# A change to a kernel

A Trainium2 kernel in raw Bass for eight cores. Each change is traced through the code before it is run; then its result is given, and at the end why.

## The inputs

From the reference program:

~~~python
kernel_name = 'mk_prb_d1_jaxref_1024_1404c6'
def setup_inputs(seed: int = 0):
    np.random.seed(seed)
    _w = jnp.asarray
    def _L0_attn_setup():
        import jax, jax.numpy as jnp
        import numpy as np
        D_MODEL = 1024
        N_HEADS = 16
        D_LATENT = 256
        HEAD_DIM = D_MODEL // N_HEADS
        def apply_rope(x):
            B, T, H, D = x.shape
            inv_freq = 1.0 / 10000.0 ** (jnp.arange(0, D, 2, dtype=jnp.float32) / D)
            t = jnp.arange(T, dtype=jnp.float32)
            freqs = t[:, None] * inv_freq[None, :]
            sin_f = jnp.sin(freqs)[None, :, None, :]
            cos_f = jnp.cos(freqs)[None, :, None, :]
            x1, x2 = jnp.split(x, 2, axis=-1)
            return jnp.concatenate([x1 * cos_f - x2 * sin_f, x1 * sin_f + x2 * cos_f], axis=-1)
        key = jax.random.key(seed)
        ks = jax.random.split(key, 10)
        B, T = (4, 4096)
        s = lambda fan_in: 1.0 / np.sqrt(fan_in)
        return {'x': jax.random.normal(ks[0], (B, T, D_MODEL), dtype=jnp.float32), 'Wq': jax.random.normal(ks[1], (D_MODEL, D_MODEL), dtype=jnp.float32) * s(D_MODEL), 'bq': jnp.zeros((D_MODEL,), jnp.float32), 'Wdown': jax.random.normal(ks[2], (D_MODEL, D_LATENT), dtype=jnp.float32) * s(D_MODEL), 'bdown': jnp.zeros((D_LATENT,), jnp.float32), 'Wup': jax.random.normal(ks[3], (D_LATENT, 2 * D_MODEL), dtype=jnp.float32) * s(D_LATENT), 'bup': jnp.zeros((2 * D_MODEL,), jnp.float32), 'Wout': jax.random.normal(ks[4], (D_MODEL, D_MODEL), dtype=jnp.float32) * s(D_MODEL), 'bout': jnp.zeros((D_MODEL,), jnp.float32)}
    _L0_attn_in = _L0_attn_setup()
    def _L0_ffn_setup():
        import jax, jax.numpy as jnp
        import numpy as np
        B, S, D, E = (2, 2048, 1024, 8)
        key = jax.random.key(seed)
        ks = jax.random.split(key, 5)
        x = jax.random.normal(ks[0], (B, S, D), dtype=jnp.float32)
        router_w = jax.random.normal(ks[1], (E, D), dtype=jnp.float32) * 0.02
        router_b = jnp.zeros((E,), dtype=jnp.float32)
        expert_w = jax.random.normal(ks[2], (E, D, D), dtype=jnp.float32) * 0.02
        expert_b = jnp.zeros((E, D), dtype=jnp.float32)
        return {'x': x, 'router_w': router_w, 'router_b': router_b, 'expert_w': expert_w, 'expert_b': expert_b}
    _L0_ffn_in = _L0_ffn_setup()
    _d = {
        "L0_attn_x": _L0_attn_in["x"],
        "L0_attn_Wq": _L0_attn_in["Wq"],
        "L0_attn_bq": _L0_attn_in["bq"],
        "L0_attn_Wdown": _L0_attn_in["Wdown"],
        "L0_attn_bdown": _L0_attn_in["bdown"],
        "L0_attn_Wup": _L0_attn_in["Wup"],
        "L0_attn_bup": _L0_attn_in["bup"],
        "L0_attn_Wout": _L0_attn_in["Wout"],
        "L0_attn_bout": _L0_attn_in["bout"],
        "L0_ffn_router_w": _L0_ffn_in["router_w"],
        "L0_ffn_router_b": _L0_ffn_in["router_b"],
        "L0_ffn_expert_w": _L0_ffn_in["expert_w"],
        "L0_ffn_expert_b": _L0_ffn_in["expert_b"],
    }
    _x0 = _d["L0_attn_x"]
    _d["L0_attn_x"] = jax.random.normal(jax.random.fold_in(jax.random.key(seed), 1), (8, 4096, 1024), dtype=_x0.dtype)
    del _x0
    return _d
~~~

## The kernel

This version passes the check below. Parts that the changes do not touch are left out, as marked.

~~~python
import numpy as np
import concourse.bass as bass
import concourse.mybir as mybir
from concourse.bass_utils import run_bass_kernel_spmd
F32 = mybir.dt.float32
BF16 = mybir.dt.bfloat16
I32 = mybir.dt.int32
AF = mybir.ActivationFunctionType
ALU = mybir.AluOpType
AX = mybir.AxisListType
NCORES = 8
T_ALL = 4096
TOK = 256
NT = T_ALL // TOK
NTILE = 39
EROWS = 4096
TABROWS = 8 * EROWS + 128
def build_core():
    nc = bass.Bass("TRN2", target_bir_lowering=False)
    def din(name, shape, dt=F32):
        return nc.dram_tensor(name, shape, dt, kind="ExternalInput").ap()
    x_d = din("x", [T_ALL, 1024])
# ... lines 23 to 33 left out
    out_d = nc.dram_tensor("out", [T_ALL + 256, 1024], F32, kind="ExternalOutput").ap()
    xs_d = nc.dram_tensor("xs", [T_ALL + 1, 1024], BF16).ap()
    tab_d = nc.dram_tensor("tab", [TABROWS, 2], I32).ap()
    EXP0 = 16512
    cur = [EXP0 + 8 * 16384]
    def at(name, shape, dt, offset):
        return nc.alloc_sbuf_tensor_at(name, shape, dt, offset=offset)
    def new(name, shape, dt):
        n = 1
        for s in shape[1:]:
            n *= s
        n *= 2 if dt == BF16 else 4
        o = cur[0]
        cur[0] += (n + 31) // 32 * 32
        assert cur[0] <= 229368, cur[0]
        return at(name, shape, dt, o)
    def hi(c):
        return EXP0 + 8192 * c + 4096
# ... lines 52 to 130 left out
    par39 = new("par39", [128, NTILE], F32)
    idf = new("idf", [128, NTILE], F32)
    gate = new("gate", [128, NTILE], F32)
    idxg = new("idxg", [128, NTILE], I32)
    idxs = new("idxs", [128, NTILE], I32)
# ... lines 136 to 148 left out
    NG = 6
# ... lines 150 to 153 left out
    mrow = new("mrow", [64, 256], I32)
    midf = at("midf", [64, 128], F32, M0 + 1280)
    mgf = at("mgf", [64, 128], F32, M0 + 1792)
    X2O = sf_off(nc, x2b[0])
    yb = [at("y%d" % b, [128, 1024], F32, X2O + 4096 * b) for b in range(4)]
# ... lines 159 to 161 left out
    with ExitStack() as st:
        e = st.enter_context
        ps = e(nc.psum_tensor("ps", [128, 4096], F32))
        ps_bf = ps[:].bitcast(BF16)
        def sem(n):
            return e(nc.semaphore(n))
# ... lines 168 to 212 left out
        a_ava = sem("a_ava")
        a_avb = sem("a_avb")
        a_apply = sem("a_apply")
        a_v = sem("a_v")
        a_rp = sem("a_rp")
        a_exp = sem("a_exp")
        a_vst = sem("a_vst")
        a_gexp = sem("a_gexp")
        a_gx = sem("a_gx")
        v_const = sem("v_const")
        v_rw = sem("v_rw")
        v_stats = sem("v_stats")
        v_negb = sem("v_negb")
        v_ght = sem("v_ght")
        v_q = sem("v_q")
        v_k = sem("v_k")
        v_xt = sem("v_xt")
        v_sub = sem("v_sub")
        v_pt = sem("v_pt")
        v_lg = sem("v_lg")
        v_oh = sem("v_oh")
        v_slot = sem("v_slot")
        v_op = sem("v_op")
        v_tab = sem("v_tab")
        v_meta = sem("v_meta")
        v_idx = sem("v_idx")
        v_y = sem("v_y")
        block = e(nc.Block())
        def re(a, pat, **kw):
            return a.rearrange(pat, **kw)
        def bank(b, n=512):
            return ps[:, 512 * b:512 * b + n]
        LG0 = 7 * 512 + 256
        RK0 = 7 * 512 + 272
        TOT0 = 7 * 512 + 288
        GT0 = 2 * 6 * 512
        GTL = 2 * 5 * 512
        XTB = [0, 4]
        RPB = [2, 6]
        def blocks(t):
            return re(t[:], "p (s c t) -> p s c t", s=7, c=8)
        @block.gpsimd
        def _(gpsimd):
            def iota(out, pat, base=0, cm=0):
                return gpsimd.iota(out, pat, base=base, channel_multiplier=cm,
                                   allow_small_or_imprecise_dtypes=True)
            def wload(dst, src, s):
                gpsimd.dma_start(out=dst, in_=src).then_inc(s, 16)
            iota(icol[:], [[0, 1]], cm=1)
            iota(irow[:], [[1, 128]])
            iota(c32[:], [[32, 4], [1, 8]])
            iota(jm[:], [[0, 4], [1, 2], [0, 16]])
            iota(je[:], [[-1, 2], [0, 16]], base=1)
            iota(w8[:], [[0, 2], [-1, 8]], base=8)
            iota(base[:], [[EROWS, 8]])
            iota(dif8[:], [[1, 8], [-1, 8]])
            iota(iota39[:], [[1, NTILE]])
            iota(i128[:], [[128, 32]])
            iota(pr8[:, 0:40], [[0, 20], [128, 2]])
            gpsimd.iota(re(meta[:], "p (c two) -> p c two", two=2)[:, :, 0],
                        [[128, 32]], base=0, channel_multiplier=1)
            fl = re(fill[:], "p (j two) -> p j two", two=2)
            gpsimd.memset(fill[:], 0)
            gpsimd.drain()
            gpsimd.iota(fl[:, :, 0], [[0, 2], [1, 128]], base=T_ALL,
                        channel_multiplier=0)
            gpsimd.drain().then_inc(g_const, 1)
            wload(wdn[:], wdn_d, d_wdn)
            for b in range(4):
                wload(wq[b][:], wq_d[b], d_wq[b])
            wload(wk[:], wk_d, d_wk)
            wload(wv[:], wv_d, d_wv)
            gpsimd.wait_ge(d_xv, 32)
            for r in range(2):
                wload(wo[:, 4096 * r:4096 * r + 4096], wo_d[r], d_wo)
            gpsimd.wait_ge(v_const, 1)
            wload(exb9[0:8, :], exb_d, d_exb)
            wload(exb9[8:9, :], bo_d, d_exb)
            def elo(c):
                wload(wx[c][:, 0:2048], exw_d[c][:, 0:2048], d_elo)
            def ehi(c):
                wload(wx[c][:, 2048:4096], exw_d[c][:, 2048:4096], d_ehi)
            def scatter(i):
                gpsimd.wait_ge(v_slot, i + 1)
                for g in range(2):
                    c = 2 * i + g
                    gpsimd.indirect_dma_start(
                        out=tab_d[:, :],
                        out_offset=bass.IndirectOffsetOnAxis(ap=sloti[:, c:c + 1], axis=0),
                        in_=meta[:, 2 * c:2 * c + 2], in_offset=None).then_inc(d_scat, 16)
            def gather(j):
                dst = xga[j] if j < 2 else xg[(j - 2) % NG]
                s = d_ga[j] if j < 2 else d_g[(j - 2) % NG]
                gpsimd.indirect_dma_start(
                    out=dst[:], out_offset=None, in_=xs_d[:, :],
                    in_offset=bass.IndirectOffsetOnAxis(ap=idxg[:, j:j + 1], axis=0),
                ).then_inc(s, 16)
# ... lines 310 to 359 left out
            for j in range(NTILE):
                if j >= 2 and j + NG < NTILE:
                    gpsimd.wait_ge(p_gx, j + 1)
                    gather(j + NG)
# ... lines 364 to 377 left out
        def _(vector):
# ... lines 379 to 411 left out
            def stats_half(i, g):
                if g == 0:
                    vector.wait_ge(d_x[i % 4], 32 * (i // 4 + 1))
                for s in range(2):
                    vector.bn_stats(out=stats[:, 12 * g + 6 * s:12 * g + 6 * s + 6],
                                    in_=xb[i % 4][g][:, 512 * s:512 * s + 512])
            def stats_aggr():
                vector.drain()
                for g in range(2):
                    vector.bn_aggr(out=mv[:, 2 * g:2 * g + 2],
                                   in_=stats[:, 12 * g:12 * g + 12])
                vector.drain().then_inc(v_stats, 1)
            def neg_mean(i):
                vector.wait_ge(a_rstd, i + 1)
                vector.scalar_tensor_tensor(
                    out=negb[:], in0=re(mv[:], "p (g two) -> p g two", two=2)[:, :, 0],
                    scalar=-1.0, in1=rinv[:], op0=ALU.mult,
                    op1=ALU.mult).then_inc(v_negb, 1)
            def xnt_evac(i):
                for g in range(2):
                    vector.wait_ge(p_xt, 2 * i + g + 1)
                    o = 1024 * (XTB[i == 1] + g)
                    vector.tensor_copy(
                        out=re(xnT[:], "p (k t) -> p k t", k=8)[:, :, 128 * g:128 * g + 128],
                        in_=re(ps_bf[:, o:o + 1024],
                               "p (k t) -> p k t", k=8)).then_inc(v_xt, 1)
            def routing1(i):
                l3 = re(lg[:], "p (g e) -> p g e", g=2)
                v3 = re(val[:], "p (g e) -> p g e", g=2)
                vector.wait_ge(p_lg, i + 1)
                tt(out=l3, in0=re(ps[:, LG0:LG0 + 16], "p (g e) -> p g e", g=2),
                   in1=rinv[:].unsqueeze(2).broadcast_to([128, 2, 8]), op=ALU.mult)
                vector.drain()
# ... lines 445 to 459 left out
                vector.drain().then_inc(v_oh, 1)
            def routing2(i):
                t3 = re(t1[:], "p (g e) -> p g e", g=2)
                o3 = re(oh[:], "p (g e) -> p g e", g=2)
                gate = re(meta_f, "p (c two) -> p c two", two=2)[:, 2 * i:2 * i + 2, 1]
                vector.wait_ge(p_rk, i + 1)
                tt(out=t3, in0=re(ps[:, RK0:RK0 + 16], "p (g e) -> p g e", g=2),
                   in1=base[:].unsqueeze(1).broadcast_to([128, 2, 8]), op=ALU.add)
                vector.wait_ge(a_gexp, i + 1)
                vector.tensor_reduce(out=den[:], in_=re(gex[:], "p (g e) -> p g e", g=2),
                                     axis=AX.X, op=ALU.add)
                vector.drain()
                tt(out=t3, in0=t3, in1=o3, op=ALU.mult)
                vector.reciprocal(out=gate, in_=den[:])
                tt(out=base[:], in0=base[:], in1=ps[:, TOT0:TOT0 + 8], op=ALU.add)
                vector.drain()
                vector.tensor_reduce(out=slotf[:], in_=t3, axis=AX.X, op=ALU.add)
                if i >= 3:
                    vector.wait_ge(p_gt, i - 2)
                tt(out=re(ghx[i % 3][:], "p (g c) -> p g c", g=2)[:, :, 0:8], in0=o3,
                   in1=gate.unsqueeze(2).broadcast_to([128, 2, 8]), op=ALU.mult)
                vector.drain()
                vector.tensor_copy(out=sloti[:, 2 * i:2 * i + 2], in_=slotf[:])
                vector.drain().then_inc(v_slot, 1)
            def proj_evac(b, dst, bias):
                d4 = re(blocks(dst)[:, 0:7:2, 2 * b:2 * b + 2, :], "p s c t -> p c s t")
                return tt(out=d4,
                          in0=re(bank(b), "p (c s t) -> p c s t", c=2, s=4),
                          in1=bias[:, 2 * b:2 * b + 2].unsqueeze(2).unsqueeze(3)
                          .broadcast_to([128, 2, 4, 64]), op=ALU.add)
            def sm1(i, h):
                s3 = re(bank(h), "p (o c) -> p o c", c=32)
                vector.wait_ge(p_s, 2 * i + h + 1)
                vector.tensor_reduce(out=mx16[h][:], in_=s3, axis=AX.X, op=ALU.max)
                vector.drain()
                if i == 0 and h == 0:
                    vector.wait_ge(d_tab, 32)
                if 2 * i + h >= 1:
                    vector.wait_ge(a_exp, 2 * i + h)
                tt(out=re(sf[:], "p (o c) -> p o c", c=32), in0=s3,
                   in1=mx16[h][:].unsqueeze(2).broadcast_to([128, 16, 32]),
                   op=ALU.subtract).then_inc(v_sub, 1)
            def sm2(i, h):
                p3 = re(pe[h][:], "p (o c) -> p o c", c=32)
                vector.wait_ge(a_exp, 2 * i + h + 1)
                vector.tensor_reduce(out=s16[:], in_=p3, axis=AX.X, op=ALU.add)
                vector.drain()
                vector.reciprocal(out=r16[:], in_=s16[:])
                vector.drain()
                tt(out=p3, in0=p3, in1=r16[:].unsqueeze(2).broadcast_to([128, 16, 32]),
                   op=ALU.mult)
                vector.drain()
                if i > 0:
                    vector.wait_ge(p_av, 2 * (i - 1) + h + 1)
                vector.transpose(out=pT[h][:], in_=pe[h][:]).then_inc(v_pt, 1)
            OPB = [[3, 2], [6, 4]]
            def op_evac(i, h, n):
                xs_ = xb[i % 4][h][:, 512 * n:512 * n + 512]
                ob = OPB[h][n] if i < NT - 1 else 2 * h + n
                vector.wait_ge(p_op, 4 * i + 2 * h + n + 1)
                tt(out=xs_, in0=bank(ob), in1=xs_, op=ALU.add).then_inc(v_op, 1)
            def tile_table():
                tm = re(tmpt[:, 0:256], "p (e m) -> p e m", e=8)
                vector.tensor_scalar(out=n8[:], in0=w8[:, 0:8], scalar1=-8.0,
                                     scalar2=float(EROWS), op0=ALU.add, op1=ALU.mult)
                vector.drain()
                tt(out=n8[:], in0=base[:], in1=n8[:], op=ALU.add)
                vector.drain()
                tt(out=tm, in0=n8[:].unsqueeze(2).broadcast_to([128, 8, 32]),
                   in1=i128[:].unsqueeze(1).broadcast_to([128, 8, 32]), op=ALU.is_gt)
                vector.drain()
                vector.tensor_reduce(out=tl8[:], in_=tm, axis=AX.X, op=ALU.add)
                vector.drain()
                vector.tensor_scalar(out=tl8[:], in0=tl8[:], scalar1=1.0, scalar2=None,
                                     op0=ALU.max)
                vector.drain()
                t8 = re(tmpt[:, 0:64], "p (e f) -> p e f", e=8)
                tt(out=t8, in0=tl8[:].unsqueeze(1).broadcast_to([128, 8, 8]),
                   in1=re(tri8[:], "p (e f) -> p e f", e=8), op=ALU.mult)
                vector.drain()
                vector.tensor_reduce(out=ce8[:], in_=t8, axis=AX.X, op=ALU.add)
                vector.drain()
                vector.tensor_scalar(out=gec[:], in0=ce8[:], scalar1=icol[:, 0:1],
                                     scalar2=None, op0=ALU.is_le)
                tj = re(tmpt[0:1, 0:8 * NTILE], "p (j e) -> p j e", e=8)
                tt(out=tj, in0=iota39[0:1, :].unsqueeze(2).broadcast_to([1, NTILE, 8]),
                   in1=ce8[0:1, :].unsqueeze(1).broadcast_to([1, NTILE, 8]), op=ALU.is_ge)
                vector.drain()
                vector.tensor_reduce(out=ejc[:], in_=gec[:], axis=AX.X, op=ALU.add)
                vector.tensor_reduce(out=ej[0:1, :], in_=tj, axis=AX.X, op=ALU.add)
                vector.drain()
                tt(out=gec[:], in0=gec[:], in1=tl8[:], op=ALU.mult)
                vector.tensor_scalar(out=tabi[0:1, 0:NTILE], in0=ej[0:1, :], scalar1=7.0,
                                     scalar2=512.0, op0=ALU.min, op1=ALU.mult)
                vector.drain()
                vector.tensor_reduce(out=csc[:], in_=gec[:], axis=AX.X, op=ALU.add)
                vector.drain()
                tt(out=csc[:], in0=icol[:], in1=csc[:], op=ALU.subtract)
                vector.drain()
                vector.scalar_tensor_tensor(out=csc[:], in0=ejc[:], scalar=32.0,
                                            in1=csc[:], op0=ALU.mult, op1=ALU.add)
                vector.drain()
                vector.tensor_scalar(out=rowi[:], in0=csc[:], scalar1=256.0, scalar2=None,
                                     op0=ALU.min)
                vector.drain().then_inc(v_tab, 1)
            def meta_rows():
                vector.wait_ge(d_meta, 16)
                mr = re(mrow[0:NTILE, :], "p (t two) -> p t two", two=2)
                mf = re(mrow_f[0:NTILE, :], "p (t two) -> p t two", two=2)
                vector.tensor_copy(out=midf[0:NTILE, :], in_=mr[:, :, 0])
                vector.tensor_copy(out=mgf[0:NTILE, :], in_=mf[:, :, 1])
                vector.drain().then_inc(v_meta, 1)
            def meta_cols():
                vector.wait_ge(p_meta, 1)
                vector.tensor_copy(out=idf[:], in_=ps[:, 1024:1024 + NTILE])
                vector.tensor_copy(out=gate[:], in_=ps[:, 1088:1088 + NTILE])
                vector.drain()
                vector.tensor_scalar(out=idxg[:], in0=idf[:], scalar1=float(T_ALL),
                                     scalar2=None, op0=ALU.min)
                vector.scalar_tensor_tensor(out=cs[:], in0=idf[:], scalar=float(T_ALL),
                                            in1=par39[:], op0=ALU.is_ge, op1=ALU.mult)
                vector.drain()
                tt(out=idxs[:], in0=idf[:], in1=cs[:], op=ALU.add)
                vector.drain().then_inc(v_idx, 1)
            def y_evac(j):
                vector.wait_ge(p_y, j + 1)
                if j == 0:
                    vector.wait_ge(d_o[2], 32 * 4)
                if j == 2:
                    vector.wait_ge(d_o[3], 32 * 4)
                if j >= 4:
                    vector.wait_ge(d_y[j % 4], 16 * (j // 4))
                vector.tensor_scalar(out=yb[j % 4][:], in0=bank(2 * (j % 3), 1024),
                                     scalar1=gate[:, j:j + 1], scalar2=None,
                                     op0=ALU.mult).then_inc(v_y, 1)
            stats_half(0, 0)
            stats_half(0, 1)
            stats_aggr()
            r3 = re(rT[:], "p (k e) -> p k e", k=8)[:, :, 0:8]
            vector.wait_ge(d_rw, 16)
            vector.tensor_reduce(out=rsum[:], in_=re(r3, "p k e -> p e k"),
                                 axis=AX.X, op=ALU.add).then_inc(v_rw, 1)
            neg_mean(0)
            vector.wait_ge(p_rw, 1)
            tt(out=r3, in0=r3, in1=ps[:, 1536:1544].unsqueeze(1).broadcast_to([128, 8, 8]),
               op=ALU.subtract).then_inc(v_rw, 1)
            xnt_evac(0)
            vector.wait_ge(d_small, 16)
            routing1(0)
            def ght_copy(i):
                vector.wait_ge(p_gt, i + 1)
                o = GT0 if i < NT - 1 else GTL
                vector.tensor_copy(out=ghT[0:32, :],
                                   in_=ps_bf[0:32, o:o + 256]).then_inc(v_ght, 1)
            def q_evacs(i):
                for b in range(4):
                    vector.wait_ge(p_q, 4 * i + b + 1)
                    proj_evac(b, qs, bq).then_inc(v_q, 1)
                    if b == 0 and i < NT - 1:
                        routing2(i)
            def k_evacs(i):
                for b in range(4):
                    vector.wait_ge(p_k, 4 * i + b + 1)
                    proj_evac(b, ks, bk).then_inc(v_k, 1)
            def stats_block(i):
                stats_half(i, 0)
                stats_half(i, 1)
                stats_aggr()
            q_evacs(0)
            k_evacs(0)
            sm1(0, 0)
            sm1(0, 1)
            stats_block(1)
            neg_mean(1)
            sm2(0, 0)
            sm2(0, 1)
            xnt_evac(1)
            routing1(1)
            stats_block(2)
            neg_mean(2)
            for i in range(1, NT - 1):
                ght_copy(i - 1)
                q_evacs(i)
                k_evacs(i)
                xnt_evac(i + 1)
                if i + 2 < NT:
                    stats_block(i + 2)
                op_evac(i - 1, 0, 0)
                routing1(i + 1)
                op_evac(i - 1, 0, 1)
                sm1(i, 0)
                sm1(i, 1)
                if i + 2 < NT:
                    neg_mean(i + 2)
                op_evac(i - 1, 1, 0)
                op_evac(i - 1, 1, 1)
                sm2(i, 0)
                sm2(i, 1)
            L = NT - 1
            routing2(L)
            tile_table()
            ght_copy(L - 1)
            q_evacs(L)
            k_evacs(L)
            meta_rows()
            op_evac(L - 1, 0, 0)
            meta_cols()
            op_evac(L - 1, 0, 1)
            sm1(L, 0)
            sm1(L, 1)
            sm2(L, 0)
            op_evac(L - 1, 1, 0)
            sm2(L, 1)
            op_evac(L - 1, 1, 1)
            ght_copy(L)
            y_evac(0)
            y_evac(1)
            for h in range(2):
                for n in range(2):
                    op_evac(L, h, n)
# ... lines 680 to 682 left out
        def _(scalar):
            def rstd(i):
                scalar.wait_ge(v_stats, i + 1)
                scalar.activation(out=lnv[:],
                                  in_=re(mv[:], "p (g two) -> p g two", two=2)[:, :, 1],
                                  func=AF.Ln, bias=epsc[:, 0:1])
                scalar.drain()
                if i > 0:
                    scalar.wait_ge(v_oh, i)
                scalar.activation(out=rinv[:], in_=lnv[:], func=AF.Exp,
                                  scale=-0.5).then_inc(a_rstd, 1)
            def apply(i):
                scalar.wait_ge(v_negb, i + 1)
                if i > 0:
                    scalar.wait_ge(p_xt, 2 * i)
                    scalar.wait_ge(d_xs, 16 * i)
                for g in range(2):
                    scalar.activation(out=xn[:, 1024 * g:1024 * g + 1024],
                                      in_=xb[i % 4][g][:],
                                      func=AF.Identity, scale=rinv[:, g:g + 1],
                                      bias=negb[:, g:g + 1]).then_inc(a_apply, 1)
            def rp_evac(i):
                scalar.wait_ge(p_rp, i + 1)
                if i > 0:
                    scalar.wait_ge(p_lg, i)
                scalar.copy(out=rp[:], in_=bank(RPB[i == 1], 256)).then_inc(a_rp, 1)
            def gate_exp(i):
                scalar.wait_ge(v_lg, i + 1)
                if i > 0:
                    scalar.wait_ge(v_slot, i)
                scalar.activation(out=gex[:], in_=lg[:], func=AF.Exp).then_inc(a_gexp, 1)
            def gx_evac(j):
                scalar.wait_ge(p_gx, j + 1)
                if j >= 2:
                    scalar.wait_ge(p_y, j - 1)
                b = 6 + j % 2
                scalar.copy(out=xgT[j % 2][:], in_=ps_bf[:, 1024 * b:1024 * b + 1024]
                            ).then_inc(a_gx, 1)
            def av_evac(i, h, s):
                scalar.wait_ge(p_av, 2 * i + h + 1)
                if i > 0:
                    scalar.wait_ge(p_op, 4 * (i - 1) + 2 * h + 2)
                for hl in range(2):
                    ins = scalar.copy(
                        out=re(oT[h][64 * hl:64 * hl + 64, :], "p (c j t) -> p c j t",
                               c=8, j=2),
                        in_=re(ps[64 * hl:64 * hl + 64, 2048:4096],
                               "p (t j l c) -> p l c j t", j=2, l=2, c=8)[:, hl])
                ins.then_inc(s, 1)
# ... lines 732 to 743 left out
            def lat_evac(i):
                scalar.wait_ge(p_lat, i + 1)
                if i > 0:
                    scalar.wait_ge(p_v, 2 * i)
                for m in range(2):
                    ins = scalar.activation(out=lat[:, 256 * m:256 * m + 256],
                                            in_=ps[:, 2560 + 256 * m:2816 + 256 * m],
                                            func=AF.Identity, bias=bdn[:, m:m + 1])
                ins.then_inc(a_lat, 1)
            def vs_evac(i):
                for r in range(2):
                    scalar.wait_ge(p_v, 2 * i + r + 1)
                    if i > 0 and r == 0:
                        scalar.wait_ge(p_vt, 2 * i)
                    for c in range(4 * r, 4 * r + 4):
                        ins = scalar.activation(
                            out=blocks(vs)[:, 0:7:2, c, :],
                            in_=re(ps[:, 2048 + 256 * c:2304 + 256 * c],
                                   "p (s t) -> p s t", s=4),
                            func=AF.Identity, bias=bvf[:, c:c + 1])
                    ins.then_inc(a_v, 1)
            def exp_half(i, h):
                scalar.wait_ge(v_sub, 2 * i + h + 1)
                if i > 0:
                    scalar.wait_ge(v_pt, 2 * (i - 1) + h + 1)
                scalar.activation(out=pe[h][:], in_=sf[:], func=AF.Exp,
                                  scale=0.125).then_inc(a_exp, 1)
            def vst_half(i, h):
                scalar.wait_ge(p_vt, 2 * i + h + 1)
                if i > 0:
                    scalar.wait_ge(p_av, 2 * (i - 1) + h + 1)
                scalar.copy(out=re(vst[h][:], "p (o l d) -> p o l d", l=2, d=64),
                            in_=re(ps_bf[:, 1024 * (2 + h):1024 * (3 + h)],
                                   "p (o d) -> p o d", d=64).unsqueeze(2)
                            .broadcast_to([128, 16, 2, 64])).then_inc(a_vst, 1)
# ... lines 779 to 813 left out
        def _(tensor):
            mm = tensor.matmul
            def xnt(i):
                for g in range(2):
                    tensor.wait_ge(a_apply, 2 * i + g + 1)
                    for k in range(8):
                        o = 1024 * (XTB[i == 1] + g) + 128 * k
                        ins = tensor.transpose(
                            out=ps_bf[:, o:o + 128],
                            in_=xn[:, 1024 * g + 128 * k:1024 * g + 128 * k + 128],
                            identity=idbf[:])
                    ins.then_inc(p_xt, 1)
            def router(i):
                if i == 0:
                    tensor.wait_ge(d_xt0, 32)
                else:
                    tensor.wait_ge(d_xt, 32 * i)
                for r in range(2):
                    for c in range(4):
                        k = 4 * r + c
                        o = 512 * RPB[i == 1]
                        ins = mm(out=ps[32 * c:32 * c + 32, o:o + 256],
                                 lhsT=rT[:, 32 * k:32 * k + 32],
                                 rhs=xT[r][:, 256 * c:256 * c + 256],
                                 start=(r == 0), stop=(r == 1), tile_position=(0, 32 * c))
                ins.then_inc(p_rp, 1)
            def logits(i):
                tensor.wait_ge(a_rp, i + 1)
                for g in range(2):
                    ins = mm(out=ps[:, LG0 + 8 * g:LG0 + 8 * g + 8],
                             lhsT=rp[:, 128 * g:128 * g + 128], rhs=sel[:],
                             start=True, stop=True)
                ins.then_inc(p_lg, 1)
            def ranks(i):
                tensor.wait_ge(v_oh, i + 1)
                mm(out=ps[:, RK0:RK0 + 8], lhsT=utri[:], rhs=oh[:, 0:8],
                   start=True, stop=True)
                mm(out=ps[:, RK0 + 8:RK0 + 16], lhsT=utri[:], rhs=oh[:, 8:16],
                   start=True, stop=False)
                mm(out=ps[:, RK0 + 8:RK0 + 16], lhsT=onesb[:], rhs=oh[:, 0:8],
                   start=False, stop=True)
                mm(out=ps[:, TOT0:TOT0 + 8], lhsT=onesb[:], rhs=oh[:, 0:8],
                   start=True, stop=False)
                mm(out=ps[:, TOT0:TOT0 + 8], lhsT=onesb[:], rhs=oh[:, 8:16],
                   start=False, stop=True).then_inc(p_rk, 1)
            def av(i, h, part):
                for o in range(4 * part, 4 * part + 4):
                    for a in range(4):
                        c0 = 512 * (4 + a) + 32 * o
                        ins = mm(out=ps[:, c0:c0 + 32],
                                 lhsT=vst[h][32 * a:32 * a + 32, 128 * o:128 * o + 128],
                                 rhs=pT[h][32 * a:32 * a + 32, 32 * o:32 * o + 32],
                                 start=True, stop=True, tile_position=(32 * a, 0))
                if part == 3:
                    ins.then_inc(p_av, 1)
            def pair(t, h, tk):
                c0 = 1536 * h + tk
                return t[64 * h:64 * h + 64, c0:c0 + 31 * 64 + 1:64]
            OPB = [[3, 2], [6, 4]]
            def outproj(i, h, n, lo, hi_):
                ob = bank(OPB[h][n] if i < NT - 1 else 2 * h + n)
                for k in range(lo, hi_):
                    if k == 0:
                        mm(out=ob, lhsT=ghT[:, 128 * h:128 * h + 128],
                           rhs=exb9[:, 512 * n:512 * n + 512], start=True, stop=False)
                    else:
                        w0 = 1024 * (k - 1) + 512 * n
                        ins = mm(out=ob, lhsT=oT[h][:, 128 * k - 128:128 * k],
                                 rhs=wo[:, w0:w0 + 512], start=False, stop=(k == 8))
                if hi_ == 9:
                    ins.then_inc(p_op, 1)
            def scores(i, h, part):
                for o in range(8 * part, 8 * part + 8):
                    for a in range(4):
                        tk = 16 * a + o
                        ins = mm(out=ps[32 * a:32 * a + 32, 512 * h + 32 * o:512 * h + 32 * o + 32],
                                 lhsT=pair(qs, h, tk), rhs=pair(ks, h, tk),
                                 start=False, stop=(o == 15), skip_group_check=True,
                                 tile_position=(64 * h, 32 * a))
                if part == 1:
                    ins.then_inc(p_s, 1)
            def vtrans(i, h, part):
                for o in range(8 * part, 8 * part + 8):
                    for a in range(4):
                        tk = 16 * a + o
                        ins = tensor.transpose(
                            out=ps_bf[32 * a:32 * a + 32,
                                      1024 * (2 + h) + 64 * o:1024 * (2 + h) + 64 * o + 64],
                            in_=pair(vs, h, tk),
                            identity=idbf[64 * h:64 * h + 64, 64 * h:64 * h + 64],
                            tile_position=(64 * h, 32 * a))
                if part == 1:
                    ins.then_inc(p_vt, 1)
            def gx(j):
                if j < 2:
                    tensor.wait_ge(d_ga[j], 16)
                else:
# ... lines 911 to 919 left out
            wreg = [tensor.alloc_register("woff%d" % q) for q in range(4)]
            def expert_tile(j):
                if j % 4 == 0:
                    tensor.reg_load(wreg, tabi[0:1, j:j + 4])
                tensor.wait_ge(a_gx, j + 1)
                if j == 4:
                    tensor.wait_ge(d_ehi, 16 * 16)
                wof = tensor.snap(wreg[j % 4], min_val=0, max_val=7 * 512)
                for n in range(2):
                    for k in range(8):
                        ins = mm(out=bank(2 * (j % 3) + n),
                                 lhsT=xgT[j % 2][:, 128 * k:128 * k + 128],
                                 rhs=wx[8 * n + k][:, bass.ds(wof, 512)],
                                 start=(k == 0), stop=(k == 7))
                        release(tensor, [wof * 2 + (EXP0 + 8192 * (8 * n + k))])
                ins.then_inc(p_y, 1)
                release(tensor, [wof * 2, wof])
            tensor.wait_ge(v_const, 2)
            tensor.wait_ge(v_rw, 1)
            mm(out=ps[:, 1536:1544], lhsT=onesf[:], rhs=rsum[:], start=True,
               stop=True).then_inc(p_rw, 1)
            xnt(0)
            tensor.wait_ge(v_rw, 2)
            router(0)
            logits(0)
            for i in range(NT):
                tensor.wait_ge(v_xt, 2 * (i + 1))
                if i == 0:
                    tensor.wait_ge(d_wdn, 16)
                if i >= 2:
                    tensor.wait_ge(a_avb, i - 1)
                for m in range(2):
                    for k in range(8):
                        ins = mm(out=ps[:, 2560 + 256 * m:2816 + 256 * m],
                                 lhsT=wdn[:, 256 * k + 128 * m:256 * k + 128 * m + 128],
                                 rhs=xnT[:, 256 * k:256 * k + 256],
                                 start=(k == 0), stop=(k == 7))
                ins.then_inc(p_lat, 1)
                if i > 0:
                    tensor.wait_ge(v_slot, i)
                    if i >= 2:
                        tensor.wait_ge(v_op, 4 * (i - 2) + 3)
                    for g in range(2):
                        ins = tensor.transpose(out=ps_bf[0:32, GT0 + 128 * g:GT0 + 128 * g + 128],
                                               in_=ghx[(i - 1) % 3][:, 32 * g:32 * g + 32],
                                               identity=idbf[:])
                    ins.then_inc(p_gt, 1)
                if i == 0:
                    tensor.wait_ge(a_rp, 1)
                for b in range(4):
                    if i == 0:
                        tensor.wait_ge(d_wq[b], 16)
                    elif b < 2:
                        tensor.wait_ge(v_sub, 2 * (i - 1) + b + 1)
                    else:
                        tensor.wait_ge(a_vst, 2 * (i - 1) + b - 1)
                    for c in range(2):
                        for k in range(8):
                            ins = mm(out=ps[:, 512 * b + 256 * c:512 * b + 256 * c + 256],
                                     lhsT=wq[b][:, 256 * k + 128 * c:256 * k + 128 * c + 128],
                                     rhs=xnT[:, 256 * k:256 * k + 256],
                                     start=(k == 0), stop=(k == 7))
                        if c == 1:
                            ins.then_inc(p_q, 1)
                        if b == 0 and c == 0 and i < NT - 1:
                            ranks(i)
                        if i > 0 and b >= 2:
                            if b == 2 and c == 0:
                                tensor.wait_ge(v_pt, 2 * (i - 1) + 1)
                                tensor.wait_ge(a_vst, 2 * (i - 1) + 1)
                                tensor.wait_ge(v_ght, i)
                                if i >= 2:
                                    tensor.wait_ge(v_op, 4 * (i - 1))
                                tensor.wait_ge(v_slot, i + 1)
                                tensor.wait_ge(a_lat, i + 1)
                            av(i - 1, 0, 2 * (b - 2) + c)
                tensor.wait_ge(a_lat, i + 1)
                if i == 0:
                    tensor.wait_ge(d_wk, 16)
                for b in range(4):
                    tensor.wait_ge(v_q, 4 * i + b + 1)
                    for c in range(2):
                        m = 2 * b + c
                        for k in range(2):
                            ins = mm(out=ps[:, 512 * b + 256 * c:512 * b + 256 * c + 256],
                                     lhsT=wk[:, 1024 * k + 128 * m:1024 * k + 128 * m + 128],
                                     rhs=lat[:, 256 * k:256 * k + 256],
                                     start=(k == 0), stop=(k == 1))
                    ins.then_inc(p_k, 1)
                if i == 0:
                    tensor.wait_ge(d_wv, 16)
                    tensor.wait_ge(v_slot, 1)
                else:
                    tensor.wait_ge(a_ava, i)
                for b in range(4):
                    for c in range(2):
                        m = 2 * b + c
                        for k in range(2):
                            o = 512 * (4 + b) + 256 * c
                            ins = mm(out=ps[:, o:o + 256],
                                     lhsT=wv[:, 1024 * k + 128 * m:1024 * k + 128 * m + 128],
                                     rhs=lat[:, 256 * k:256 * k + 256],
                                     start=(k == 0), stop=(k == 1))
                    if b % 2 == 1:
                        ins.then_inc(p_v, 1)
                if i > 0 and i + 1 < NT:
                    tensor.wait_ge(v_k, 4 * i + 3)
                    xnt(i + 1)
                    router(i + 1)
                if i > 0:
                    tensor.wait_ge(v_k, 4 * (i + 1))
                    tensor.wait_ge(a_ava, i)
                    if i == 1:
                        tensor.wait_ge(d_wo, 32)
                        tensor.wait_ge(d_exb, 32)
                    outproj(i - 1, 0, 0, 0, 3)
                    tensor.wait_ge(a_v, 2 * (i + 1))
                    tensor.wait_ge(v_pt, 2 * i)
                    tensor.wait_ge(a_vst, 2 * i)
                    for q in range(4):
                        av(i - 1, 1, q)
                        if q < 3:
                            outproj(i - 1, 0, 0, 3 + 2 * q, 5 + 2 * q)
                tensor.wait_ge(v_k, 4 * (i + 1))
                if i == NT - 1:
                    tensor.wait_ge(v_meta, 1)
                    tensor.transpose(out=ps[:, 1024:1024 + NTILE], in_=midf[0:NTILE, :],
                                     identity=id32[0:NTILE, 0:NTILE])
                    tensor.transpose(out=ps[:, 1088:1088 + NTILE], in_=mgf[0:NTILE, :],
                                     identity=id32[0:NTILE, 0:NTILE]).then_inc(p_meta, 1)
                if i > 0 and i + 1 < NT:
                    tensor.wait_ge(v_xt, 2 * (i + 2))
                for h in range(2):
                    mm(out=bank(h), lhsT=umat[:],
                       rhs=emat[:].unsqueeze(1).broadcast_to([128, 16, 32]),
                       start=True, stop=False, skip_group_check=True)
                tensor.wait_ge(d_xq, 32 * (i + 1))
                tensor.wait_ge(d_xk, 32 * (i + 1))
                scores(i, 0, 0)
                if i > 0 and i + 1 < NT:
                    tensor.wait_ge(a_rp, i + 2)
                if i == NT - 1:
                    tensor.wait_ge(v_idx, 1)
                if i > 0:
                    outproj(i - 1, 0, 1, 0, 4)
                scores(i, 0, 1)
                if i > 0:
                    outproj(i - 1, 0, 1, 4, 9)
                scores(i, 1, 0)
                if i > 0:
                    tensor.wait_ge(a_avb, i)
                else:
                    tensor.wait_ge(a_v, 2)
                if i > 0 and i + 1 < NT:
                    logits(i + 1)
                if i > 0:
                    outproj(i - 1, 1, 0, 0, 3)
                scores(i, 1, 1)
                if i > 0:
                    outproj(i - 1, 1, 0, 3, 6)
                    tensor.wait_ge(v_op, 4 * (i - 1) + 2)
                tensor.wait_ge(d_xv, 32 * (i + 1))
                vtrans(i, 0, 0)
                if i > 0:
                    outproj(i - 1, 1, 0, 6, 9)
                vtrans(i, 0, 1)
                if i > 0:
                    outproj(i - 1, 1, 1, 0, 4)
                vtrans(i, 1, 0)
                if i > 0:
                    outproj(i - 1, 1, 1, 4, 9)
                vtrans(i, 1, 1)
                if i == NT - 2:
                    ranks(NT - 1)
                if i == 0:
                    tensor.wait_ge(a_v, 2)
                    xnt(1)
                    router(1)
                    logits(1)
            L = NT - 1
            tensor.wait_ge(v_op, 4 * L)
            gx(0)
            gx(1)
            for g in range(2):
                ins = tensor.transpose(out=ps_bf[0:32, GTL + 128 * g:GTL + 128 * g + 128],
                                       in_=ghx[L % 3][:, 32 * g:32 * g + 32],
                                       identity=idbf[:])
            ins.then_inc(p_gt, 1)
            tensor.wait_ge(d_elo, 16 * 16)
            tensor.wait_ge(v_sub, 2 * NT)
            expert_tile(0)
            tensor.wait_ge(a_gx, 2)
            tensor.wait_ge(v_pt, 2 * L + 1)
            tensor.wait_ge(a_vst, 2 * L + 1)
            tensor.wait_ge(v_ght, NT)
            for q in range(4):
                av(L, 0, q)
            tensor.wait_ge(a_vst, 2 * NT)
            expert_tile(1)
            tensor.wait_ge(v_pt, 2 * NT)
            tensor.wait_ge(a_ava, NT)
            for q in range(4):
                av(L, 1, q)
            tensor.wait_ge(v_y, 1)
            outproj(L, 0, 0, 0, 9)
            outproj(L, 0, 1, 0, 9)
            tensor.wait_ge(a_avb, NT)
# ... lines 1127 to 1130 left out
            for j in range(2, NTILE):
                if j + 1 < NTILE:
                    gx(j + 1)
                if j == 3:
                    tensor.wait_ge(v_op, 4 * NT - 2)
                if j == 4:
                    tensor.wait_ge(v_op, 4 * NT)
                if j >= 5:
                    tensor.wait_ge(v_y, j - 2)
                expert_tile(j)
        @block.sync
        def _(sync):
            def dma(dst, src, s, slow=False):
                sync.dma_start(out=dst, in_=src,
                               allow_slow_non_contiguous=slow).then_inc(s, 16)
            def xload(i):
                for g in range(2):
                    r0 = TOK * i + 128 * g
                    dma(xb[i % 4][g][:], x_d[r0:r0 + 128, :], d_x[i % 4])
            def xtload(i):
                sync.wait_ge(p_rp, i)
                for r in range(2):
                    dma(xT[r][:], xT_d[i][:, 1024 * r:1024 * r + 1024], d_xt)
            def xsstore(i):
                sync.wait_ge(a_apply, 2 * (i + 1))
                dma(re(xs_d[TOK * i:TOK * (i + 1), :], "(g p) n -> p g n", p=128),
                    re(xn[:], "p (g n) -> p g n", g=2), d_xs)
            def swap(t, s):
                v = re(t[:], "p (s n) -> p s n", s=7)
                dma(v[0:64, 1:4:2], v[64:128, 0:3:2], s)
                dma(v[64:128, 3:6:2], v[0:64, 4:7:2], s)
            def ostore(i, h):
                sync.wait_ge(v_op, 4 * i + 2 * h + 2)
                dma(out_d[TOK * i + 128 * h:TOK * i + 128 * h + 128, :],
                    xb[i % 4][h][:], d_o[i % 4])
# ... lines 1166 to 1175 left out
            for i in range(NT):
                sync.wait_ge(v_q, 4 * (i + 1))
                swap(qs, d_xq)
                sync.wait_ge(v_k, 4 * (i + 1))
                swap(ks, d_xk)
                sync.wait_ge(a_v, 2 * (i + 1))
# ... lines 1182 to 1201 left out
def release(engine, values):
    for v in values:
        engine.free_register(engine.get_value_cache().lower(v))
def sf_off(nc, t):
    return t.manual_sbuf_range[0]
# ... lines 1207 to 1213 left out
    def rows(w):
        k = w.shape[0] // 128
        return c_(w.reshape(k, 128, -1).transpose(1, 0, 2).reshape(128, -1))
# ... lines 1217 to 1246 left out
~~~

## The check

Each version is built for the chip and then run in the instruction-level simulator with its race detector on. The run must end, and the outputs must be finite and agree with the reference within bounds. A version can fail by a data race, a semaphore race, a deadlock, NaN or inf, wrong values, a read of memory that it has not written, or a refusal by the build. The simulator fills memory that was never written with NaN and refuses most reads of bytes that still belong to an earlier tile.

## Change 1, to the kernel above

~~~diff
--- before.py
+++ after.py
@@ -248,7 +248,7 @@
         GT0 = 2 * 6 * 512
         GTL = 2 * 5 * 512
         XTB = [0, 4]
-        RPB = [2, 6]
+        RPB = [3, 6]
         def blocks(t):
             return re(t[:], "p (s c t) -> p s c t", s=7, c=8)
         @block.gpsimd
@@ -512,7 +512,7 @@
                 if i > 0:
                     vector.wait_ge(p_av, 2 * (i - 1) + h + 1)
                 vector.transpose(out=pT[h][:], in_=pe[h][:]).then_inc(v_pt, 1)
-            OPB = [[3, 2], [6, 4]]
+            OPB = [[2, 3], [6, 4]]
             def op_evac(i, h, n):
                 xs_ = xb[i % 4][h][:, 512 * n:512 * n + 512]
                 ob = OPB[h][n] if i < NT - 1 else 2 * h + n
@@ -571,8 +571,8 @@
                 vector.drain().then_inc(v_meta, 1)
             def meta_cols():
                 vector.wait_ge(p_meta, 1)
-                vector.tensor_copy(out=idf[:], in_=ps[:, 1024:1024 + NTILE])
-                vector.tensor_copy(out=gate[:], in_=ps[:, 1088:1088 + NTILE])
+                vector.tensor_copy(out=idf[:], in_=ps[:, 1536:1536 + NTILE])
+                vector.tensor_copy(out=gate[:], in_=ps[:, 1600:1600 + NTILE])
                 vector.drain()
                 vector.tensor_scalar(out=idxg[:], in0=idf[:], scalar1=float(T_ALL),
                                      scalar2=None, op0=ALU.min)
@@ -615,8 +615,8 @@
                 for b in range(4):
                     vector.wait_ge(p_q, 4 * i + b + 1)
                     proj_evac(b, qs, bq).then_inc(v_q, 1)
-                    if b == 0 and i < NT - 1:
-                        routing2(i)
+                    if i == 0 and b == 0:
+                        routing2(0)
             def k_evacs(i):
                 for b in range(4):
                     vector.wait_ge(p_k, 4 * i + b + 1)
@@ -638,6 +638,7 @@
             stats_block(2)
             neg_mean(2)
             for i in range(1, NT - 1):
+                routing2(i)
                 ght_copy(i - 1)
                 q_evacs(i)
                 k_evacs(i)
@@ -869,7 +870,7 @@
             def pair(t, h, tk):
                 c0 = 1536 * h + tk
                 return t[64 * h:64 * h + 64, c0:c0 + 31 * 64 + 1:64]
-            OPB = [[3, 2], [6, 4]]
+            OPB = [[2, 3], [6, 4]]
             def outproj(i, h, n, lo, hi_):
                 ob = bank(OPB[h][n] if i < NT - 1 else 2 * h + n)
                 for k in range(lo, hi_):
@@ -955,6 +956,8 @@
                                  rhs=xnT[:, 256 * k:256 * k + 256],
                                  start=(k == 0), stop=(k == 7))
                 ins.then_inc(p_lat, 1)
+                if 0 < i < NT - 1:
+                    ranks(i)
                 if i > 0:
                     tensor.wait_ge(v_slot, i)
                     if i >= 2:
@@ -981,8 +984,8 @@
                                      start=(k == 0), stop=(k == 7))
                         if c == 1:
                             ins.then_inc(p_q, 1)
-                        if b == 0 and c == 0 and i < NT - 1:
-                            ranks(i)
+                        if i == 0 and b == 0 and c == 0:
+                            ranks(0)
                         if i > 0 and b >= 2:
                             if b == 2 and c == 0:
                                 tensor.wait_ge(v_pt, 2 * (i - 1) + 1)
@@ -1043,9 +1046,9 @@
                 tensor.wait_ge(v_k, 4 * (i + 1))
                 if i == NT - 1:
                     tensor.wait_ge(v_meta, 1)
-                    tensor.transpose(out=ps[:, 1024:1024 + NTILE], in_=midf[0:NTILE, :],
+                    tensor.transpose(out=ps[:, 1536:1536 + NTILE], in_=midf[0:NTILE, :],
                                      identity=id32[0:NTILE, 0:NTILE])
-                    tensor.transpose(out=ps[:, 1088:1088 + NTILE], in_=mgf[0:NTILE, :],
+                    tensor.transpose(out=ps[:, 1600:1600 + NTILE], in_=mgf[0:NTILE, :],
                                      identity=id32[0:NTILE, 0:NTILE]).then_inc(p_meta, 1)
                 if i > 0 and i + 1 < NT:
                     tensor.wait_ge(v_xt, 2 * (i + 2))
@@ -1077,7 +1080,7 @@
                 scores(i, 1, 1)
                 if i > 0:
                     outproj(i - 1, 1, 0, 3, 6)
-                    tensor.wait_ge(v_op, 4 * (i - 1) + 2)
+                    tensor.wait_ge(v_op, 4 * (i - 1) + 1)
                 tensor.wait_ge(d_xv, 32 * (i + 1))
                 vtrans(i, 0, 0)
                 if i > 0:
@@ -1085,6 +1088,7 @@
                 vtrans(i, 0, 1)
                 if i > 0:
                     outproj(i - 1, 1, 1, 0, 4)
+                    tensor.wait_ge(v_op, 4 * (i - 1) + 2)
                 vtrans(i, 1, 0)
                 if i > 0:
                     outproj(i - 1, 1, 1, 4, 9)
~~~

### Trace

1. The hunks in order.
   - `RPB = [3, 6]`: router output for every tile except 1 moves from bank 2 to bank 3.
   - Vector `OPB = [[2, 3], [6, 4]]`: op_evac of h=0 reads bank 2 for n=0 and bank 3 for n=1.
   - meta_cols reads columns 1536 and 1600 (bank 3) instead of 1024 and 1088 (bank 2).
   - q_evacs calls routing2 only for tile 0. The main vector loop calls routing2(i) before ght_copy(i-1).
   - Tensor `OPB` matches the vector copy.
   - ranks(i) for 0<i<15 moves to just after the latent matmuls. ranks(0) stays inside the q loop.
   - The meta transposes write 1536 and 1600.
   - The wait before vtrans(i,0,0) drops to `v_op >= 4(i-1)+1`, and `4(i-1)+2` is added before vtrans(i,1,0).

2. Bank 3 at startup. The `p_rw` matmul writes 1536:1544 in bank 3, and router(0) now writes bank 3 as well. Does router(0) overwrite columns still being read? The Vector subtract that reads them raises v_rw to 2, and `tensor.wait_ge(v_rw, 2)` precedes router(0). The q matmuls of tile 0 then wait `a_rp >= 1`, so bank 3 is free for b=3. Router(1) uses bank 6, as before.

3. Router for tiles 2 to 15. Tensor iteration i from 1 to 14 has
   `tensor.wait_ge(v_k, 4 * i + 3)`, `xnt(i + 1)`, `router(i + 1)`.
   The k projections write bank(b) for b=0..3, and `proj_evac(b, ks, bk).then_inc(v_k, 1)` reads bank(b). At i=1, v_k is 4 after tile 0. The wait for 7 proves that banks 0, 1 and 2 of tile 1 are evacuated. The evacuation of bank 3 raises v_k to 8. xnt(2) writes banks 0 and 1, which are covered. router(2) computes `o = 512 * RPB[0] = 1536`, which is bank 3, on all four 32-partition groups, columns 1536:1792. The Vector read of bank 3 covers columns 1536:2048 and is not covered by 7. With the old RPB the target was bank 2, for which 7 was exactly enough.

4. Does another printed line order the b=3 evacuation before router(i+1)?
   - On Tensor, the v projections sit between k and router. Their wait is `a_ava >= i`, about the AV result of tile i-1, which says nothing of v_k.
   - xnt(i+1) waits a_apply. Scalar's apply(i+1) waits v_negb i+2, p_xt and d_xs. For i=1, neg_mean(2) comes before the vector loop. In general neg_mean(i+1) is issued in vector iteration i-1, ahead of k_evacs(i). None of these implies v_k = 4i+4.
   - After k_evacs(i), Vector's next step is xnt_evac(i+1), which needs xnt(i+1). A later Vector signal therefore cannot be what released xnt(i+1).
   - router waits `d_xt >= 32*(i+1)`. xtload(i+1) itself waits only p_rp, the end of router(i).
   - The later `tensor.wait_ge(v_k, 4 * (i + 1))` stands after router.

   The sync and scalar loop calls are partly left out, so the place of xtload and xsstore in the sync queue is not shown. A position after the sync wait on v_k could in principle supply an order, but no printed line does.

5. Is the overlap material? Tensor writes while Vector reads the same bank, quadrants and columns. The Trainium skill's PSUM page says that the chip neither arbitrates nor stalls such a pair, and that guarding has to go by bank and quadrant. The transposes of xnt(i+1) only add time and are not a completion signal for Vector. The pair is unordered for i=1 through 14.

6. Moved ranks. At i=1 Tensor writes bank 7 at 3856:3872 and 3872:3880. The older owners of bank 7 are the v projections and the AV result. Tile 0's v evacuation was awaited by `a_v >= 2`. For i>=2, `a_avb >= i-1` precedes the latent matmuls, and `a_v >= 2*i` was awaited in the previous iteration. The latent output is columns 2560:3072, bank 5, so it does not meet bank 7. `v_oh >= i+1` covers the reads of the logits and the writes of oh.

7. Can the new routing2 place deadlock? routing2(i) waits p_rk i+1, from ranks(i), which Tensor issues before waiting v_slot i. v_slot i comes from routing2(i-1), one iteration earlier. For i=3, `p_gt >= 1` was raised at Tensor iteration 1. ght_copy(i-1) then waits p_gt i, which needs v_slot i and v_op 4(i-2)+3. op_evac(i-2,1,0) belongs to the previous vector iteration. The a_gexp wait depends on gate_exp, whose place in the scalar loop is left out; its printed waits are v_lg and v_slot i, both raised earlier. No cycle shows. av at b=2 still waits v_slot i+1, so the bank 7 reads of routing2(i) are finished before AV writes it.

8. Output projection. outproj(i-1,0,0) now writes bank 2 after `v_k >= 4(i+1)`. outproj(i-1,0,1) writes bank 3 after `a_rp >= i+2`, so the scalar read of the router result is finished by then. vtrans h=0 writes bank 2 after v_op 4(i-1)+1, the evacuation of n=0. vtrans h=1 writes bank 3 after 4(i-1)+2, the evacuation of n=1. Both new thresholds match the swapped banks.

9. Last tile, i=15. The meta transposes write bank 3 after v_k 64, so the k result there has been read. outproj(14,0,0) occupies bank 2. outproj(14,0,1) enters bank 3 after `v_idx >= 1`, which follows the meta_cols reads. Vector's op_evac(14,0,0) ahead of meta_cols needs only a p_op already issued. Router is not called here.

10. Weighing. The swap of banks 2 and 3 is consistent in OPB, the meta columns, vtrans and a_rp, and the routing move keeps its orders. The wait ahead of router(i+1) still counts three k evacuations, while the target is now the fourth bank. From i=1 on, that leaves a Tensor write and a Vector read of bank 3 unordered by any printed line. The forecast is a data race in PSUM; the remaining doubt is an order hidden in the omitted sync and scalar loops.

Verdict before the run: it fails with a data race (chance of passing: 10 in 100).

### Result

The version failed with a data race.

~~~text
PsumBankConflict: PSUM bank conflict (core 0): PE WRITE(ps) and the earlier DVE READ(ps) both use PSUM bank 3, partitions 0-31, and nothing orders them: the earlier instruction is DVE instruction #107 and engine PE is only synchronized with DVE instructions through #106.
Prior Instruction I-812 : DVE TensorTensor out=[dt.bfloat16@ks_90_set+384:[[3584, 128], [64, 2], [1024, 4], [1, 64]]] in=[dt.float32@ps_set+1536:[[4096, 128], [1, 512]], dt.float32@sml_sb_106_set+14:[[34, 128], [1, 2], [0, 4], [0, 64]]] op=AluOpType.add  update:S[v_k]++1
Current Instruction I-4002 :  PE Matmult out=[dt.float32@ps_set+1536:[[4096, 32], [1, 256]]] in=[dt.float32@xT0_61_set:[[1024, 128], [1, 256]], dt.float32@rT_75_set:[[256, 128], [1, 32]]] start_tensor_calc=True stop_tensor_calc=False tile_size=(128, 32) tile_position=(0, 0) 
~~~

## Trying a fix

Step 3. I-812 is the `ks` evacuation of bank 3, columns 1536:2048, DVE #107; PE is synchronized only through #106. I-4002 is the router matmul at 1536. The repair must wait for the fourth `v_k` increment before `router(i + 1)`; `xnt(i + 1)` needs no more.

~~~diff
--- before.py
+++ after.py
@@ -1029,4 +1029,5 @@
                     tensor.wait_ge(v_k, 4 * i + 3)
                     xnt(i + 1)
+                    tensor.wait_ge(v_k, 4 * (i + 1))
                     router(i + 1)
                 if i > 0:
~~~

At `4 * (i + 1)` all four evacuations of the tile are complete, so the router writes a free bank 3. Those evacuations need only `p_k` counts already issued, so the earlier wait closes no cycle. The swapped output banks, meta columns and moved ranks recount cleanly. What remains is the left-out Scalar order around `gate_exp`, or a second fault that the first one hid; both look unlikely. Chance of passing: 88 in 100.

The patched version passed the check.

The run confirms that the count of four closes the race and that the added wait causes no deadlock in the simulator; the patched version was not run on a chip. The patch cures the fault. It gives up the overlap of `router(i + 1)` with the fourth k evacuation, while `xnt(i + 1)` keeps its earlier start. The passing run covers the moved ranks and the swapped banks only together.

## Why change 1 failed

Between engines, PSUM has to be ordered by bank and 32-partition quadrant; that is the rule on the Trainium skill's PSUM page, and the message applies it. Before the change the router's bank was 2, and `tensor.wait_ge(v_k, 4 * i + 3)` was just enough for that bank. The page says that a TensorE write against a VectorE read there raises an error and mostly returns wrong data to the reader, so a chip would be harmed whenever the two overlap (not run).

The trace in hindsight. Step 3 decided it, with the count taken at i=1. Step 4 tested the other signals and, with the sync and scalar loops partly left out, kept one doubt: `xtload` or `xsstore` might order the pair through the sync queue. The result settles that doubt, since the detector found no order at all. Step 7's view of `gate_exp` rested on a left-out place in the scalar loop; the patched version, which keeps those moves, shows no deadlock in the simulator.

To carry over. When a matmul's output moves to another PSUM bank, recount each counting wait in front of it against the evacuation of the new bank; a threshold that was exact for bank 2 can be one short for bank 3.
